# A change to a kernel

A Trainium2 kernel in raw Bass. Each change is traced through the code before it is run; then its result is given, and at the end why.

## The inputs

The reference program's inputs, by name, type and shape:

~~~text
x: float32 [1250, 1024]
src: int32 [21250]
dst: int32 [21250]
edge_weight: float32 [21250]
L0_gnn_bias: float32 [1024]
L1_gnn_rms_w: float32 [1024]
L1_gnn_W_down: float32 [1024, 256]
L1_gnn_Wl: float32 [256, 256]
L1_gnn_Wr: float32 [256, 256]
L1_gnn_att: float32 [4, 64]
L1_gnn_W_up: float32 [256, 1024]
L2_gnn_W: float32 [1024, 1024]
L2_gnn_b: float32 [1024]
L3_gnn_W_self0: float32 [1024, 1024]
L3_gnn_W_neigh0: float32 [1024, 1024]
L3_gnn_b0: float32 [1024]
L3_gnn_W_self1: float32 [1024, 1024]
L3_gnn_W_neigh1: float32 [1024, 1024]
L3_gnn_b1: float32 [1024]
~~~

## The kernel

This version passes the check below. Parts that the changes do not touch are left out, as marked.

~~~python
from contextlib import ExitStack
import concourse.bass as bass
from concourse import mybir
DT = mybir.dt
F32, F32R, I32 = DT.float32, DT.float32r, DT.int32
ALU = mybir.AluOpType
ACT = mybir.ActivationFunctionType
AX = mybir.AxisListType
P = 128
NODES, EDGES = 1250, 21250
FEAT, HID, HEADS = 1024, 256, 4
HEAD_DIM = HID // HEADS
BLOCKS = -(-NODES // P)
# ... lines 14 to 68 left out
def setup(nc, io, g, edge_fields):
    with ExitStack() as ctx:
# ... lines 71 to 124 left out
        def _(act):
            act.wait_ge(one_ready, 1)
            for part in range(2):
                nc.scalar.activation(g["counts_t"][:, part * BLOCKS // 2:(part + 1) * BLOCKS // 2, :],
                                     g["one"][:, :].unsqueeze(2).to_broadcast([P, BLOCKS // 2, ROWS]), ACT.Copy,
# ... lines 130 to 133 left out
        def _(dve):
# ... lines 135 to 189 left out
            nc.vector.tensor_tensor(cell_span[:, :], most[1][:, :], cell_first[:, :], ALU.subtract)\
# ... lines 191 to 203 left out
            nc.vector.tensor_tensor(g["part_sign"][:, 1:2], below[:, 2:3], g["part_sign"][:, 0:1], ALU.subtract)
# ... lines 205 to 231 left out
            nc.vector.tensor_tensor(edge_limits[:, SUBS:], edge_limits[:, SUBS:], edge_limits[:, 0:SUBS],
                                    ALU.subtract)
# ... lines 234 to 258 left out
def clear_weights(nc, g, part):
    span = slice(part * WEIGHT_BATCHES // 2, (part + 1) * WEIGHT_BATCHES // 2)
    return nc.scalar.activation(g["weights_held"][0:CELL_COLS, span, :],
                                g["one"][0:CELL_COLS, :].unsqueeze(2)
                                .to_broadcast([CELL_COLS, WEIGHT_BATCHES // 2, BATCH * P]), ACT.Copy, scale=0.0)
def load_table(nc, g, function):
    nc.scalar.activation(g["table_loaded"][:, :], g["one"][:, :], function)
def build_graph(nc, g, edge_fields, wt_d, w_hi, w_lo, xt_first, xt_d):
# ... lines 267 to 271 left out
    with nc.Fori(0, rounds), ExitStack() as ctx:
# ... lines 273 to 333 left out
        def _(dve):
            nc.vector.memset(ones[:, :].bitcast(F32), 1.0)
            nc.vector.tensor_scalar(src_high[:, :], fields[:, :, 1], 7, None, ALU.logical_shift_right)
            nc.vector.tensor_scalar(key, fields[:, :, 0], g["cell_base"][0:CELLS, :], float(BLOCKS),
                                    ALU.subtract, ALU.mult)
# ... lines 339 to 349 left out
            def make_hot(b):
                s, tiles = b % 2, slice(b * BATCH, (b + 1) * BATCH)
                for hot, held, width, ready in ((src_hot[s], edge_src, P, src_ready),
# ... lines 353 to 356 left out
                    elif b >= 2:
# ... lines 358 to 391 left out
        def _(act):
            load_table(nc, g, ACT.Copy)
            act.wait_ge(weight_turned, 2)
            nc.scalar.activation(edge_weight[:, :, :].rearrange("p g t -> p t g"),
                                 turn_ps[1][:, 0:2 * CELLS].rearrange("p (t g) -> p t g", t=2), ACT.Copy)\
                .then_inc(weight_kept, 1)
            act.wait_ge(weight_kept, 1)
            def weigh_hot(b):
# ... lines 400 to 403 left out
                for t in range(2 * BATCH):
                    last = nc.scalar.activation(src_weight[s][:, t, :], src_hot[s][:, t, :].bitcast(F32), ACT.Copy,
                                                scale=edge_weight[:, b * BATCH + t // 2, t % 2:t % 2 + 1])
                last.then_inc(weighted_ready, 1)
            def split_weights(k):
                act.wait_ge(raw_ready[k], 16)
                nc.scalar.activation(w_hi[:, k, :], w_lo[:, k, :].bitcast(F32), ACT.Copy)
# ... lines 411 to 480 left out
class WeightSplit:
# ... lines 482 to 496 left out
    def high(self, act, nc, blocks=None):
        for k in blocks or range(self.blocks):
            act.wait_ge(self.raw_ready[k % self.slots], 16 * (k // self.slots + 1))
            scale = 1.0 if self.scale is None else self.scale[:, k:k + 1]
            nc.scalar.activation(self.hi[:, k, :], self.raw[:, k % self.slots, :], ACT.Copy, scale=scale)\
                .then_inc(self.hi_ready, 1)
    def low(self, dve, nc):
        for k in range(self.blocks):
            dve.wait_ge(self.hi_ready, k + 1)
            scale = 1.0 if self.scale is None else self.scale[:, k:k + 1]
            nc.vector.scalar_tensor_tensor(out=self.lo[:, k, :], in0=self.raw[:, k % self.slots, :], scalar=scale,
                                           in1=self.hi[:, k, :].bitcast(F32), op0=ALU.mult,
                                           op1=ALU.subtract).then_inc(self.raw_free, 1)
# ... lines 510 to 521 left out
class Norm:
# ... lines 523 to 531 left out
    def program(self, dve, nc, out, x, n):
# ... lines 533 to 539 left out
        return nc.vector.tensor_scalar(out, x, self.mean_var[:, 0:1], self.rstd[:, :], ALU.subtract,
                                       ALU.mult)
def front_stage(nc, g, io, w_hi, w_lo, xt_first, x1_d, xl_d, xr_d, loop_d, best, summed, first_src, dst_wide):
    EARLY, CLEAR, LAST_FILL = BLOCKS - 3, 4, 48
    LAST_ROW = (BLOCKS - 1) * P
    with ExitStack() as ctx:
# ... lines 546 to 562 left out
        xr = [m.sb(f"xr_{part}", [P, 2, HID], F32R) for part in ("hi", "lo")]
# ... lines 564 to 574 left out
        xr_ps = m.ps("xr_ps", [P, HID])
        names = "rms_ready bias_ready w_lo_ready xt_hi_ready xt_lo_ready multiplied y_ps_free bias_added normed turned " \
                "squared yt_hi_ready yt_lo_ready down_whole down_ready down_turned dt_hi_ready dt_lo_ready " \
                "xl_whole xl_ready xr_hi_ready xr_lo_ready xr_ready xr_whole att_ready best_clear first_loaded last_scored"
# ... lines 579 to 587 left out
        def own_scores(engine, first, end, nodes=SUB):
# ... lines 589 to 606 left out
        def _(sp):
# ... lines 608 to 622 left out
            def store_heads(tile):
# ... lines 624 to 626 left out
                sp.wait_ge(s["xr_lo_ready"], tile + 1)
                for d, part in zip(xr_d, xr):
# ... lines 629 to 672 left out
        def _(pe):
# ... lines 674 to 685 left out
                    held, weight = ((xt_hi, w_hi), (xt_lo, w_hi), (xt_hi, w_lo))[part]
                    for a in range(0, FEAT, HALF):
                        last = nc.tensor.matmul(y_ps[:, a:a + HALF], held[u][:, k, :], weight[:, k, a:a + HALF],
                                                start=(n == 0), stop=(n == len(passes) - 1))
                if half == 1:
                    last.then_inc(s["multiplied"], 1)
            def turn(tile):
                pe.wait_ge(s["normed"], tile + 1)
                if tile >= 1:
                    pe.wait_ge(s["yt_lo_ready"], tile)
                for k in range(KB):
                    last = nc.tensor.transpose(yt_ps[:, k * P:(k + 1) * P], y[:, tile % 2, k * P:(k + 1) * P],
                                               g["ident"][:, :])
                last.then_inc(s["turned"], 1)
            def multiply_turned(tile):
                pe.wait_ge(s["yt_lo_ready"], tile + 1)
                pe.wait_ge(s["down_ready"], tile)
                product(nc, down_ps, yt_hi, yt_lo, w, width=HID).then_inc(s["down_whole"], 1)
            def turn_down(tile):
                pe.wait_ge(s["down_ready"], tile + 1)
                pe.wait_ge(s["dt_lo_ready"], tile)
                for k in range(KH):
                    last = nc.tensor.transpose(dt_ps[:, k * P:(k + 1) * P], down[:, k * P:(k + 1) * P],
                                               g["ident"][:, :])
                last.then_inc(s["down_turned"], 1)
            def multiply_down(tile):
                pe.wait_ge(s["dt_lo_ready"], tile + 1)
                pe.wait_ge(s["xr_ready"], tile)
                product(nc, xl_ps, dt_hi, dt_lo, left, width=HID)
                product(nc, xr_ps, dt_hi, dt_lo, right, width=HID).then_inc(s["xl_whole"], 1)
            for tile in range(BLOCKS + 2):
                if tile < BLOCKS:
                    multiply(tile, 0)
                if tile >= 2:
                    turn_down(tile - 2)
                if 1 <= tile <= BLOCKS:
                    turn(tile - 1)
                if tile < BLOCKS:
                    multiply(tile, 1)
                if tile >= 2:
                    multiply_down(tile - 2)
                if 1 <= tile <= BLOCKS:
                    multiply_turned(tile - 1)
            pe.wait_ge(s["y_ps_free"], BLOCKS)
            for _ in range(LAST_FILL):
                nc.tensor.matmul(y_ps[:, 0:PAIR], g["mask"][:, :],
                                 g["att_wide"][:, :, :].rearrange("p k e -> p (k e)"), start=True, stop=True)
        @block.scalar
        def _(act):
            def split_x(tile):
                u = tile % 2
                if tile >= 1:
                    act.wait_ge(xt_ready[u], 16 * ((tile + 1) // 2 if u else tile // 2))
                if tile >= 2:
                    act.wait_ge(s["multiplied"], tile - 1)
                nc.scalar.activation(xt_hi[u][:, :, :], xt[u][:, :, :], ACT.Copy)\
                    .then_inc(s["xt_hi_ready"], 1)
            def square_sum(tile):
                u = tile % 2
                act.wait_ge(s["normed"], tile + 1)
                if tile >= 2:
                    act.wait_ge(s["down_ready"], tile - 1)
                nc.scalar.activation(square[:, :], y[:, u, :], ACT.Square, accum_out=rms[:, u, 0:1])
                act.drain()
                nc.scalar.activation(rms[:, u, 1:2], rms[:, u, 0:1], ACT.Sqrt, scale=1.0 / FEAT,
                                     bias=g["rms_eps"][:, :]).then_inc(s["squared"], 1)
            def take_turned(tile):
                act.wait_ge(s["turned"], tile + 1)
                if tile >= 1:
                    act.wait_ge(s["down_whole"], tile)
                nc.scalar.activation(yt_hi[:, :, :].rearrange("p b n -> p (b n)"), yt_ps[:, :], ACT.Copy)\
                    .then_inc(s["yt_hi_ready"], 1)
            def take_down(tile):
                act.wait_ge(s["down_turned"], tile + 1)
                if tile >= 1:
                    act.wait_ge(s["xl_whole"], tile)
                nc.scalar.activation(dt_hi[:, :, :].rearrange("p b n -> p (b n)"), dt_ps[:, :], ACT.Copy)\
                    .then_inc(s["dt_hi_ready"], 1)
            def take_heads(tile):
                u = tile % 2
# ... lines 766 to 775 stand in the diff
            for tile in range(BLOCKS + 2):
                if tile >= 2:
                    take_heads(tile - 2)
                if tile < BLOCKS:
                    norm.root(act, nc, g, tile + 1)
                    square_sum(tile)
                if tile == 0:
                    act.wait_ge(s["rms_ready"], 16)
                    for split in (w, left, right):
                        split.high(act, nc)
                if tile == 0:
                    take_turned(0)
                if tile + 2 < BLOCKS:
                    split_x(tile + 2)
                if 1 <= tile <= BLOCKS:
                    take_down(tile - 1)
                if 1 <= tile < BLOCKS:
                    take_turned(tile)
            scores_stored(act, BLOCKS - 1)
            own_scores(act, EARLY * P // SUB, LAST_ROW // SUB)
            own_scores(act, LAST_ROW // SUB, LAST_ROW // SUB + 1, LAST_ROW % SUB)
            act.wait_ge(s["xr_whole"], BLOCKS)
            last_scores(act, 1)
            messages_stored(act, BLOCKS)
            own_messages(act, EARLY * P // SUB, SUBS, range(HEADS // 2, HEADS))
        @block.vector
        def _(dve):
            def split_x(tile):
                u = tile % 2
                dve.wait_ge(s["xt_hi_ready"], tile + 1)
                if tile >= 2:
                    dve.wait_ge(s["multiplied"], tile - 1)
                nc.vector.tensor_tensor(xt_lo[u][:, :, :], xt[u][:, :, :],
                                        xt_hi[u][:, :, :].bitcast(F32), ALU.subtract).then_inc(s["xt_lo_ready"], 1)
            def add_bias(tile):
                u = tile % 2
                dve.wait_ge(x_ready[u], 16 * (tile // 2 + 1))
                nc.vector.tensor_tensor(x[:, u, :], x[:, u, :], bias[:, :], ALU.add).then_inc(s["bias_added"], 1)
            def finish(tile):
                u = tile % 2
                dve.wait_ge(s["bias_added"], tile + 1)
                if tile >= 2:
                    dve.wait_ge(y_stored[u], 16 * (tile // 2))
                    dve.wait_ge(s["squared"], tile - 1)
                    dve.wait_ge(s["turned"], tile - 1)
                dve.wait_ge(s["multiplied"], tile + 1)
                nc.vector.tensor_tensor(y[:, u, :], y_ps[:, :], x[:, u, :], ALU.add).then_inc(s["y_ps_free"], 1)
                dve.drain()
                norm.program(dve, nc, y[:, u, :], y[:, u, :], tile + 1).then_inc(s["normed"], 1)
            def scale_down(tile):
                u = tile % 2
                dve.wait_ge(s["squared"], tile + 1)
                nc.vector.reciprocal(rms[:, u, 1:2], rms[:, u, 1:2])
                dve.drain()
                dve.wait_ge(s["down_whole"], tile + 1)
                if tile >= 1:
                    dve.wait_ge(s["down_turned"], tile)
                nc.vector.tensor_scalar(down[:, :], down_ps[:, :], rms[:, u, 1:2], None, ALU.mult)\
                    .then_inc(s["down_ready"], 1)
            def take_turned(tile):
                dve.wait_ge(s["yt_hi_ready"], tile + 1)
                nc.vector.tensor_tensor(yt_lo[:, :, :].rearrange("p b n -> p (b n)"), yt_ps[:, :],
                                        yt_hi[:, :, :].rearrange("p b n -> p (b n)").bitcast(F32),
                                        ALU.subtract).then_inc(s["yt_lo_ready"], 1)
            def take_down(tile):
                dve.wait_ge(s["dt_hi_ready"], tile + 1)
                nc.vector.tensor_tensor(dt_lo[:, :, :].rearrange("p b n -> p (b n)"), dt_ps[:, :],
                                        dt_hi[:, :, :].rearrange("p b n -> p (b n)").bitcast(F32),
# ... lines 844 to 855 stand in the diff
                dve.drain()
                nc.vector.tensor_tensor(loop_sum[:, :], loop_sum[:, :], att_row[:, :], ALU.mult)
                dve.drain()
                nc.vector.tensor_reduce(loop_score[:, u, :].rearrange("p (t k) -> p k t", t=2),
                                        loop_sum[:, :].rearrange("p (k t d) -> p k t d", k=KH, t=2),
                                        AX.X, ALU.add).then_inc(s["xr_whole"], 1)
            split_x(0)
            for k in range(KB):
                nc.vector.tensor_tensor(w_lo[:, k, :], w_lo[:, k, :].bitcast(F32), w_hi[:, k, :].bitcast(F32),
                                        ALU.subtract).then_inc(s["w_lo_ready"], 1)
            split_x(1)
            dve.wait_ge(s["bias_ready"], 16)
            add_bias(0)
# ... lines 869 to 877 stand in the diff
                        split.low(dve, nc)
                    dve.wait_ge(s["att_ready"], 16)
                    add_bias(1)
                    take_turned(0)
                if tile + 2 < BLOCKS:
                    split_x(tile + 2)
                    add_bias(tile + 2)
                if 1 <= tile <= BLOCKS:
                    take_down(tile - 1)
                if 1 <= tile < BLOCKS:
                    take_turned(tile)
                if tile == CLEAR:
                    nc.vector.memset(best[:, :, :], 0.0)
                    nc.vector.memset(summed[:, :, :, :], 1.0).then_inc(s["best_clear"], 1)
# ... lines 892 to 898 stand in the diff
    rounds = nc.values_load(g["rounds"][0:1, 1:2], min_val=1, max_val=ROUNDS)
    with nc.Fori(0, rounds) as again, ExitStack() as ctx:
        m = Memory(nc, ctx, "attention")
        def slots(name, shape, dtype=F32, n=2):
            return [m.sb(f"{name}{s}", shape, dtype) for s in range(n)]
        src = [first_src] + slots("src", [P, SUB_TILES], I32)
        dst = slots("dst", [P, SUB_TILES], I32, 3)
        xr = slots("xr", [P, HID], F32R, 3)
        got = slots("got", [P, SUB_TILES, HID], F32, 3)
        hot_t = slots("hot_t", [P, WINDOW], F32R, 3)
        scaled = slots("scaled", [P, KH * PAIR])
        bent = slots("bent", [P, KH * PAIR], F32, 3)
        bent_r = slots("bent_r", [P, KH * PAIR], F32R, 3)
        pair_max = slots("pair_max", [P, PAIRS_HELD, KH])
        new_max = m.sb("new_max", [P, KH])
        new_best = slots("new_best", [P, KH], F32R)
        fall = slots("fall", [P, KH])
        shift = slots("shift", [P, KH, 2], F32R)
        clamped = slots("clamped", [P, SUB_TILES, HEADS])
        keep = slots("keep", [SUB, HEADS])
        hot = slots("hot", [P, SUB_TILES + 1, SUB])
        weighted = slots("weighted", [P, SUB_TILES, HEADS, HEAD_DIM + 1])
        inverse = m.sb("inverse", [SUB, HEADS])
        mixed = slots("mixed", [SUB, HID])
        nothing = m.sb("nothing", [ROWS - SUB * SUBS, HID])
        message_ps = [m.ps(f"message_ps{s}", [P, KH, PAIR]) for s in range(2)]
        spread_ps = [m.ps(f"spread_ps{s}", [P, KH, PAIR]) for s in range(2)]
        score_ps = [m.ps(f"score_ps{s}", [P, SUB_TILES + 1, HEADS]) for s in range(2)]
        mix_ps = [m.ps(f"mix_ps{s}", [2 * SUB, HEADS, HEAD_DIM + 1]) for s in range(2)]
        cleared, nothing_made, nothing_stored = (m.sem(n) for n in "cleared nothing_made nothing_stored".split())
        src_ready, dst_ready, xr_ready, raw_ready = (
            m.sems(f"{n}_ready", k) for n, k in (("src", 3), ("dst", 3), ("xr", 3), ("raw", RAWS)))
        dst_wide_ready, w_high_ready, w_low_ready, next_loaded, ahead_loaded = (
            m.sem(n) for n in "dst_wide_ready w_high_ready w_low_ready next_loaded ahead_loaded".split())
        got_ready = [m.sems(f"got_ready{s}_", PAIRS_HELD) for s in range(3)]
        m.gathered = [sem for slot in got_ready for sem in slot]
        hot_t_ready, message_ready, scaled_ready, bent_ready, bent_r_ready, scored, maxed = (
            m.sem(n) for n in "hot_t_ready message_ready scaled_ready bent_ready bent_r_ready scored maxed".split())
        shift_ready, shifted, clamp_ready, exp_ready, keep_ready, hot_ready = (
            m.sem(n) for n in "shift_ready shifted clamp_ready exp_ready keep_ready hot_ready".split())
        weighed, mixed_in, out_ready = (m.sem(n) for n in "weighed mixed_in out_ready".split())
        mixed_stored = m.sems("mixed_stored")
        block = m.block(gpsimd_works=True)
        @block.sync
        def _(sp):
            def load(j):
                base = sp.value_load(g["edge_first"][0:1, j:j + 1], min_val=0, max_val=P * ROW_EDGES - GROUP)
                edge = sp.snap(base + again * WINDOW, min_val=0, max_val=EDGES_HELD - WINDOW)
                window = bass.ds(edge, WINDOW)
                if j >= 3:
                    sp.wait_ge(got_ready[j % 3][PAIRS_HELD - 1], 32 * (j // 3))
                if j >= 1:
                    sp.dma_start(src[j % 3][:, :], src_d[window].rearrange("(p t) -> p t", p=P))\
                        .then_inc(src_ready[j % 3], 16)
                    sp.wait_ge(hot_t_ready, j)
                    sp.dma_start(dst_wide[:, :], dst_d[window].partition_broadcast(P)).then_inc(dst_wide_ready, 16)
                if j >= 3:
                    sp.wait_ge(shifted, j - 2)
                else:
                    sp.wait_ge(cleared, j + 1)
                for part in range(2):
                    sp.dma_start(xr[j % 3][part * SUB:(part + 1) * SUB, :].bitcast(F32),
                                 xr_d[part][j * SUB:(j + 1) * SUB, :]).then_inc(xr_ready[j % 3], 16)
                if j >= 3:
                    sp.wait_ge(hot_ready, j - 2)
                sp.dma_start(dst[j % 3][:, :], dst_d[window].rearrange("(p t) -> p t", p=P))\
                    .then_inc(dst_ready[j % 3], 16)
            def fetch(k):
                if k >= RAWS:
                    sp.wait_ge(w_low_ready, k - RAWS + 1)
                sp.dma_start(fetched.raw[k % RAWS][:, :], fetched.rows[k]).then_inc(raw_ready[k % RAWS], 16)
            def load_next():
                base = sp.value_load(g["edge_first"][0:1, 0:1], min_val=0, max_val=P * ROW_EDGES - GROUP)
                edge = sp.snap(base + again * WINDOW + WINDOW, min_val=0, max_val=EDGES_HELD - WINDOW)
                window = bass.ds(edge, WINDOW)
                last = SUBS - 1 - (SUBS - 1) % 3
                sp.wait_ge(got_ready[0][PAIRS_HELD - 1], 32 * (last // 3 + 1))
                sp.dma_start(src[0][:, :], src_d[window].rearrange("(p t) -> p t", p=P)).then_inc(next_loaded, 16)
                sp.wait_ge(hot_t_ready, SUBS)
                sp.dma_start(dst_wide[:, :], dst_d[window].partition_broadcast(P)).then_inc(next_loaded, 16)
# ... lines 979 to 994 left out
            load(3)
            for j in range(4, SUBS):
                load(j)
                store(j - 4)
                for k, visit in enumerate(FETCH_VISITS):
                    if j == visit:
                        fetch(k)
                if j == AHEAD_VISIT:
                    load_ahead()
            load_next()
            for j in range(SUBS - 4, SUBS):
                store(j)
            sp.wait_ge(next_loaded, 32)
            sp.wait_ge(nothing_stored, 16)
            sp.wait_ge(ahead_loaded, 16 * (len(fetched.x) + len(fetched.mixed)))
            for r in range(RAWS):
                sp.wait_ge(raw_ready[r], 16 * (len(fetched.rows) // RAWS))
            for s in range(2):
                sp.wait_ge(mixed_stored[s], 16 * (SUBS // 2))
        @block.gpsimd
        def _(pool):
            for j in range(SUBS):
                s = j % 3
                if j >= 1:
                    pool.wait_ge(src_ready[s], 16 * (j // 3 + (1 if s else 0)))
                for t in range(SUB_TILES):
                    if 1 <= j <= 2 and t % 2 == 0:
                        pool.wait_ge(message_ready, (j - 1) * PAIRS_HELD + 1 + t // 2)
                    if j >= 3 and t % PAIRS_HELD == 0:
                        pool.wait_ge(weighed, 2 * (j - 3) + 1 + t // PAIRS_HELD)
                    pool.indirect_dma_start(got[s][:, t, :], None, xl_d,
                                            bass.IndirectOffsetOnAxis(src[s][:, t:t + 1], 0))\
                        .then_inc(got_ready[s][t // 2], 16)
        @block.tensor
        def _(pe):
            def messages(i):
                j, q, b = i // PAIRS_HELD, i % PAIRS_HELD, i % 2
                s = j % 3
                if i == 0:
                    pe.wait_ge(cleared, 1)
                if q == 0:
                    pe.wait_ge(xr_ready[s], 32 * (j // 3 + 1))
                    pe.wait_ge(hot_t_ready, j + 1)
                pe.wait_ge(got_ready[s][q], 32 * (j // 3 + 1))
                if i >= 2:
                    pe.wait_ge(bent_ready, i - 1)
                for u in range(2):
                    for k in range(KH):
                        nc.tensor.matmul(message_ps[b][:, k, u * P:(u + 1) * P],
                                         got[s][:, 2 * q + u, k * P:(k + 1) * P], g["ident"][:, :],
                                         is_transpose=True, start=(u == 0 and k == 0), stop=False,
                                         skip_group_check=True)
                for k in range(KH):
                    last = nc.tensor.matmul(message_ps[b][:, k, :], xr[s][:, k * P:(k + 1) * P],
                                            hot_t[s][:, q * PAIR:(q + 1) * PAIR], start=False,
                                            stop=(k == KH - 1), skip_group_check=True)
                last.then_inc(message_ready, 1)
            def score(i):
                j, q, b, c = i // PAIRS_HELD, i % PAIRS_HELD, i % 2, i % 3
                if i >= 2:
                    pe.wait_ge(maxed, i - 1)
                if q == 0 and j >= 2:
                    pe.wait_ge(clamp_ready, j - 1)
                    pe.wait_ge(keep_ready, j - 1)
                nc.tensor.matmul(spread_ps[b][:, :, :], g["mask"][:, :],
                                 hot_t[j % 3][:, q * PAIR:(q + 1) * PAIR].unsqueeze(1)
                                 .to_broadcast([P, KH, PAIR]), start=True, stop=False, skip_group_check=True)
                pe.wait_ge(bent_ready, i + 1)
                for u in range(2):
                    for k in range(KH):
                        nc.tensor.matmul(score_ps[j % 2][:, 2 * q + u, :],
                                         bent[c][:, k * PAIR + u * P:k * PAIR + (u + 1) * P],
                                         g["att_pick"][:, k, :], start=(q == 0 and u == 0 and k == 0),
                                         stop=False, skip_group_check=True)
                pe.wait_ge(bent_r_ready, i + 1)
                for k in range(KH):
                    last = nc.tensor.matmul(spread_ps[b][:, k, :], g["att_wide"][:, k, :],
                                            bent_r[c][:, k * PAIR:(k + 1) * PAIR], start=False,
                                            stop=(k == KH - 1), skip_group_check=True)
                last.then_inc(scored, 1)
# ... lines 1075 to 1083 stand in the diff
                                     skip_group_check=True)
                for t in range(2):
                    last = nc.tensor.matmul(score_ps[j % 2][0:SUB, SUB_TILES, t * KH:(t + 1) * KH],
                                            g["ident"][:, t * SUB:(t + 1) * SUB], fall[j % 2][:, :],
                                            start=False, stop=(t == 1), skip_group_check=True)
                last.then_inc(shifted, 1)
                if j >= 1:
                    mix(j - 1, range(MIX_END, SUB_TILES))
                else:
                    fill(6)
            def mix(j, tiles):
                for t in tiles:
                    if t % PAIRS_HELD == 0:
                        pe.wait_ge(weighed, 2 * j + t // PAIRS_HELD + 1)
                    if t == 0 and j >= 2:
                        pe.wait_ge(out_ready, j - 1)
                    last = nc.tensor.matmul(mix_ps[j % 2][:, :, :].rearrange("p h d -> p (h d)"),
                                            hot[j % 2][:, t:t + 2, :].rearrange("p t n -> p (t n)"),
                                            weighted[j % 2][:, t].rearrange("p h d -> p (h d)"), start=(t == 0),
                                            stop=(t == SUB_TILES - 1))
                    if t == SUB_TILES - 1:
                        last.then_inc(mixed_in, 1)
            def fill(n):
                for _ in range(n):
                    nc.tensor.matmul(mix_ps[1][:, :, :].rearrange("p h d -> p (h d)")[:, 0:PAIR],
                                     g["mask"][:, 0:2 * SUB], g["att_wide"][:, :, :].rearrange("p k e -> p (k e)"),
                                     start=True, stop=True)
            fill(FIRST_FILL)
            for i in range(LAST + PAIRS_HELD + 2):
                j, q = i // PAIRS_HELD, i % PAIRS_HELD
                if i < LAST:
                    messages(i)
                if q == 3 and 1 <= j <= SUBS:
                    take_shift(j - 1)
                if 2 <= i < LAST + 2:
                    score(i - 2)
                if q < 2 and 2 <= j <= SUBS:
                    mix(j - 2, [q])
                if q == 2 and 2 <= j <= SUBS:
                    mix(j - 2, range(2, MIX_MID))
                if q == 0 and j == SUBS + 1:
                    mix(j - 2, range(SUB_TILES))
                if j < 2:
                    fill(4)
            pe.wait_ge(bent_ready, LAST)
            for _ in range(LAST_FILL):
                nc.tensor.matmul(message_ps[0][:, 0, :], g["mask"][:, :],
                                 g["att_wide"][:, :, :].rearrange("p k e -> p (k e)"), start=True, stop=True)
        @block.scalar
        def _(act):
            load_table(nc, g, ACT.Exp)
            def scale(i):
                b = i % 2
                act.wait_ge(message_ready, i + 1)
                if i >= 2:
                    act.wait_ge(bent_ready, i - 1)
                nc.scalar.activation(scaled[b][:, :], message_ps[b][:, :, :].rearrange("p k e -> p (k e)"),
                                     ACT.Copy, scale=SLOPE).then_inc(scaled_ready, 1)
            def bend(i):
                c = i % 3
                act.wait_ge(bent_ready, i + 1)
                if i >= 3:
                    act.wait_ge(scored, i - 2)
                nc.scalar.activation(bent_r[c][:, :], bent[c][:, :], ACT.Copy).then_inc(bent_r_ready, 1)
            def exponentials(j):
                b = j % 2
                act.wait_ge(shifted, j + 1)
                if j >= 2:
                    act.wait_ge(out_ready, j - 1)
                nc.scalar.activation(keep[b][:, :].rearrange("p (k t) -> p t k", t=2),
                                     score_ps[b][0:SUB, SUB_TILES, :].rearrange("p (t k) -> p t k", t=2), ACT.Exp)\
                    .then_inc(keep_ready, 1)
                act.wait_ge(clamp_ready, j + 1)
                if j >= 2:
                    act.wait_ge(mixed_in, j - 1)
                nc.scalar.activation(weighted[b][:, :, :, HEAD_DIM], clamped[b][:, :, :], ACT.Exp)\
                    .then_inc(exp_ready, 1)
            def high(k):
                act.wait_ge(raw_ready[k % RAWS], 16 * (k // RAWS + 1))
                nc.scalar.activation(fetched.hi[k], fetched.raw[k % RAWS][:, :], ACT.Copy).then_inc(w_high_ready, 1)
            for i in range(LAST + PAIRS_HELD):
                j, q = i // PAIRS_HELD, i % PAIRS_HELD
# ... lines 1166 to 1174 left out
        def _(dve):
            def clear(s):
                nc.vector.memset(xr[s][:, :].bitcast(F32), 0.0).then_inc(cleared, 1)
# ... lines 1178 to 1194 left out
            def take_max(i):
                j, q = i // PAIRS_HELD, i % PAIRS_HELD
# ... lines 1197 to 1199 left out
            def take_best(j):
# ... lines 1201 to 1209 left out
                nc.vector.tensor_tensor(fall[b][:, :], best[:, j, :], now, ALU.subtract)
# ... lines 1211 to 1229 left out
            def weigh(j, half):
                b, tiles = j % 2, slice(half * PAIRS_HELD, (half + 1) * PAIRS_HELD)
                dve.wait_ge(exp_ready, j + 1)
                dve.wait_ge(hot_ready, j + 1)
                nc.vector.tensor_tensor(weighted[b][:, tiles, :, 0:HEAD_DIM].rearrange("p t h d -> p (t h) d"),
                                        got[j % 3][:, tiles, :].rearrange("p t (h d) -> p (t h) d", h=HEADS),
                                        weighted[b][:, tiles, :, HEAD_DIM:].rearrange("p t h d -> p (t h) d")
                                        .to_broadcast([P, PAIRS_HELD * HEADS, HEAD_DIM]), ALU.mult)\
# ... lines 1238 to 1257 left out
            def low(k):
                dve.wait_ge(w_high_ready, k + 1)
                nc.vector.tensor_tensor(fetched.lo[k], fetched.raw[k % RAWS][:, :], fetched.hi[k].bitcast(F32),
                                        ALU.subtract).then_inc(w_low_ready, 1)
# ... lines 1262 to 1271 left out
            for i in range(LAST + PAIRS_HELD + 2):
                j, q = i // PAIRS_HELD, i % PAIRS_HELD
# ... lines 1274 to 1310 left out
def layers_stage(nc, g, io, mixed_d, x1_d, x2_d, x3_d, self_d, hidden_d, out_d, fetched):
# ... lines 1312 to 1335 left out
    with ExitStack() as ctx:
# ... lines 1337 to 1493 left out
        def _(pe):
# ... lines 1495 to 1603 left out
            for phase in range(1, PHASES):
                for t in range(BLOCKS):
                    if (phase, t) == (LAST_SUM, LAST):
                        add_up_last()
                    elif phase in SUMS:
# ... lines 1609 to 1618 left out
        def _(act):
            load_table(nc, g, ACT.Sqrt)
            def weight_high(phase, k):
# ... lines 1622 to 1626 left out
                elif phase != GCN and k < KB - 1:
                    act.wait_ge(w_free, TURNED.index(phase - 1) * (KB - 1) + k + 1)
                elif phase != GCN:
                    act.wait_ge(multiplied, unit(phase, 0))
                nc.scalar.activation(w_hi[k], raw[r % RAWS], ACT.Copy).then_inc(w_high_ready, 1)
            def take_mixed(t):
# ... lines 1633 to 1635 left out
                nc.scalar.activation(mixed_hi[t % 2][:, :, :].rearrange("p b n -> p (b n)"), mixed_turn(t), ACT.Copy)\
                    .then_inc(mixed_high, 1)
            def take_turned(phase, t):
# ... lines 1639 to 1643 left out
                elif phase in TURNED:
                    act.wait_ge(multiplied, unit(phase, 0))
                nc.scalar.activation(hi[t], turn_ps[:, :], ACT.Copy).then_inc(turned_high, 1)
            def take_dense(phase, t):
# ... lines 1648 to 1650 left out
                nc.scalar.activation(hi[t], y_ps[n % 2][:, :], ACT.Copy, scale=scale).then_inc(dense_high, 1)
# ... lines 1652 to 1683 left out
        def _(dve):
            def weight_low(phase, k):
                r = raw_number(phase, k)
                dve.wait_ge(w_high_ready, r + 1)
                nc.vector.tensor_tensor(w_lo[k], raw[r % RAWS], w_hi[k].bitcast(F32), ALU.subtract)\
                    .then_inc(w_low_ready, 1)
            def take_mixed(t):
                dve.wait_ge(mixed_high, t + 1)
                nc.vector.tensor_tensor(mixed_lo[t % 2][:, :, :].rearrange("p b n -> p (b n)"), mixed_turn(t),
                                        mixed_hi[t % 2][:, :, :].rearrange("p b n -> p (b n)").bitcast(F32),
                                        ALU.subtract).then_inc(mixed_low, 1)
            def take_turned(phase, t):
                dve.wait_ge(turned_high, turn_number(phase, t) + 1)
                nc.vector.tensor_tensor(lo[t], turn_ps[:, :], hi[t].bitcast(F32), ALU.subtract).then_inc(turned_low, 1)
            def take_dense(phase, t):
# ... lines 1699 to 1701 left out
                nc.vector.scalar_tensor_tensor(out=lo[t], in0=y_ps[n % 2][:, :], scalar=scale, in1=hi[t].bitcast(F32),
                                               op0=ALU.mult, op1=ALU.subtract).then_inc(y_ps_free, 1)
# ... lines 1704 to 1771 left out
            def finish_last():
# ... lines 1773 to 1788 left out
                for h in range(2):
                    columns = slice(h * HALF, (h + 1) * HALF)
                    nc.vector.tensor_scalar(out[:, columns], out[:, columns], norm.mean_var[:, 0:1], norm.rstd[:, :],
                                            ALU.subtract, ALU.mult).then_inc(half_normed, 1)
# ... lines 1793 to 1813 left out
            for phase in range(1, PHASES):
                for t in range(BLOCKS):
# ... lines 1816 to 1821 left out
                    elif phase in (HIDDEN_SUM, LAST_SUM):
# ... lines 1823 to 1934 left out
~~~

## The check

Each version is built for the chip and then run in the instruction-level simulator with its race detector on. The run must end, and the outputs must be finite and agree with the reference within bounds. A version can fail by a data race, a semaphore race, a deadlock, NaN or inf, wrong values, a read of memory that it has not written, or a refusal by the build. The simulator fills memory that was never written with NaN and refuses most reads of bytes that still belong to an earlier tile.

## Change 1, to the kernel above

~~~diff
--- before.py
+++ after.py
@@ -766,10 +766,13 @@
                 act.wait_ge(s["xl_whole"], tile + 1)
                 if tile >= 2:
                     act.wait_ge(xr_stored[u], 48 * (tile // 2))
-                nc.scalar.activation(xr[0][:, u, :], xr_ps[:, :], ACT.Copy).then_inc(s["xr_hi_ready"], 1)
+                if tile < BLOCKS - 1:
+                    nc.scalar.activation(xr[0][:, u, :], xr_ps[:, :], ACT.Copy).then_inc(s["xr_hi_ready"], 1)
                 if tile >= 2:
                     act.wait_ge(xl_stored[u], 16 * (tile // 2))
                 nc.scalar.activation(xl[:, u, :], xl_ps[:, :], ACT.Copy).then_inc(s["xl_ready"], 1)
+                if tile == BLOCKS - 1:
+                    nc.scalar.activation(xr[0][:, u, :], xr_ps[:, :], ACT.Copy).then_inc(s["xr_hi_ready"], 1)
             split_x(0)
             load_table(nc, g, ACT.Sqrt)
             split_x(1)
@@ -844,12 +847,18 @@
                                         ALU.subtract).then_inc(s["dt_lo_ready"], 1)
             def take_heads(tile):
                 u = tile % 2
-                dve.wait_ge(s["xr_hi_ready"], tile + 1)
-                nc.vector.tensor_tensor(xr[1][:, u, :], xr_ps[:, :], xr[0][:, u, :].bitcast(F32), ALU.subtract)\
-                    .then_inc(s["xr_lo_ready"], 1)
+                if tile < BLOCKS - 1:
+                    dve.wait_ge(s["xr_hi_ready"], tile + 1)
+                if tile < BLOCKS - 1:
+                    nc.vector.tensor_tensor(xr[1][:, u, :], xr_ps[:, :], xr[0][:, u, :].bitcast(F32), ALU.subtract)\
+                        .then_inc(s["xr_lo_ready"], 1)
                 dve.wait_ge(s["xl_ready"], tile + 1)
                 nc.vector.tensor_tensor(loop_sum[:, :], xr_ps[:, :], xl[:, u, :], ALU.add)\
                     .then_inc(s["xr_ready"], 1)
+                if tile == BLOCKS - 1:
+                    dve.wait_ge(s["xr_hi_ready"], tile + 1)
+                    nc.vector.tensor_tensor(xr[1][:, u, :], xr_ps[:, :], xr[0][:, u, :].bitcast(F32), ALU.subtract)\
+                        .then_inc(s["xr_lo_ready"], 1)
                 dve.drain()
                 nc.vector.scalar_tensor_tensor(out=loop_sum[:, :], in0=loop_sum[:, :], scalar=SLOPE,
                                                in1=loop_sum[:, :], op0=ALU.mult, op1=ALU.max)
@@ -869,9 +878,11 @@
             for tile in range(BLOCKS + 2):
                 if tile < BLOCKS:
                     finish(tile)
+                if tile == BLOCKS - 1:
+                    scale_down(tile - 1)
                 if tile >= 2:
                     take_heads(tile - 2)
-                if 1 <= tile <= BLOCKS:
+                if 1 <= tile <= BLOCKS and tile != BLOCKS - 1:
                     scale_down(tile - 1)
                 if tile == 0:
                     for split in (w, left, right):
@@ -892,7 +903,7 @@
 def attention_stage(nc, g, src_d, dst_d, xl_d, xr_d, best, summed, x1_d, mixed_d, fetched, first_src, dst_wide):
     PAIRS_HELD = SUB_TILES // 2
     LAST = SUBS * PAIRS_HELD
-    MIX_MID, MIX_END, FIRST_FILL, LAST_FILL = 4, 7, 32, 24
+    MIX_MID, MIX_END, FIRST_FILL, LAST_FILL = 4, 8, 32, 24
     RAWS = len(fetched.raw)
     FETCH_VISITS, SPLIT_VISITS = (4, 4, 5, 5, 6, 8, 11, 14, 17, 19), (5, 8, 11, 14, 17)
     AHEAD_VISIT, AHEAD_NEEDS = 14, -(-len(fetched.mixed) * P // SUB)
@@ -1075,9 +1086,9 @@
             def take_shift(j):
                 pe.wait_ge(shift_ready, j + 1)
                 for t in range(SUB_TILES):
-                    if t == PAIRS_HELD and j >= 1:
-                        mix(j - 1, range(MIX_MID, MIX_END))
-                    elif t == PAIRS_HELD:
+                    if t and t % 2 == 0 and j >= 1:
+                        mix(j - 1, [MIX_MID + t // 2 - 1])
+                    elif t == PAIRS_HELD and j == 0:
                         fill(6)
                     nc.tensor.matmul(score_ps[j % 2][:, t, :], hot_t[j % 3][:, t * P:(t + 1) * P],
                                      shift[j % 2][:, :, :].rearrange("p k t -> p (k t)"), start=False, stop=False,
~~~

### Trace

1. The diff, hunk by hunk.
   - ACT `take_heads`: for tile `BLOCKS - 1` the `xl` copy (`xl_ps`, `xl_ready`) precedes the `xr[0]` copy (`xr_ps`, `xr_hi_ready`).
   - DVE `take_heads`: for that tile the `loop_sum` add (`xl_ready`, `xr_ready`) precedes the `xr[1]` subtract (`xr_hi_ready`, `xr_lo_ready`).
   - DVE main loop: at `tile == BLOCKS - 1`, `scale_down(tile - 1)` moves ahead of `take_heads(tile - 2)`. It touches `rms`, `down_ps`, `down`.
   - `MIX_END` goes from 7 to 8.
   - PE `take_shift`: mixes of the previous window become single tiles at even `t`. Banks are `mix_ps` and `score_ps`; the semaphores are `weighed` and `mixed_in`.

2. Constants. `BLOCKS = -(-1250 // 128)` = 10, so the changed tile is 9, slot u = 1, handled at loop trip 11. The moved `scale_down` is `scale_down(8)` at trip 9. The old guard ran it for trips 1 to 10. The new pair covers trip 9 once and the others once, so no call is lost or doubled.

3. ACT hunk, counts. For tiles 0 to 8 the order is unchanged. For tile 9 ACT waits `xl_whole` 10, `xr_stored[1]` at 192 and `xl_stored[1]` at 64, copies `xl`, then copies `xr[0]`. Each of `xl_ready` and `xr_hi_ready` still gets one increment, reaching 10. Does the later `xr[0]` copy lose the guard on its slot? `act.wait_ge(xr_stored[u], 48 * (tile // 2))` still stands earlier on the same queue.

4. DVE hunk, data. Tile 9 waits `xl_ready` 10, adds `xr_ps` and `xl` into `loop_sum`, increments `xr_ready`, waits `xr_hi_ready` 10, then subtracts into `xr[1]`. Is `xr[1]` overwritten before its old store finished? `xr_hi_ready` 10 follows ACT's `xr_stored` wait. Is `xr[0]` read before it is written? The same wait closes that. The next in-place use of `loop_sum` comes after `dve.drain()`, which follows both instructions.

5. Can PE overwrite `xr_ps` early? `xr_ready` now rises before the subtract has read `xr_ps`. The consumer is `pe.wait_ge(s["xr_ready"], tile)` in `multiply_down(tile)`. Value 10 would release `multiply_down(10)`, but the loop ends at trip 11 with `multiply_down(9)`, which needs 9. The `LAST_FILL` matmuls write `y_ps`. The store path prints `sp.wait_ge(s["xr_lo_ready"], tile + 1)`, so it cannot take a half-made `xr` pair.

6. A cycle between ACT and DVE at tile 9? ACT's two copies wait on nothing from DVE's tile 9, so `xl_ready` and `xr_hi_ready` both arrive. DVE waits in the order in which ACT produces. No cycle.

7. PSUM bank sharing at tile 9. After `xl_ready`, DVE's add reads `xr_ps` while ACT's next instruction, the `xr[0]` copy, also reads `xr_ps`. Before the change, DVE reached `xr_ps` only after `xr_hi_ready`, while ACT had moved on to `xl_ps`. The Trainium skill's PSUM page says that a ScalarE read and a VectorE read of one bank and quadrant at the same time raise `PSUM_COLLISION`. On silicon this pair is therefore unsafe. As a memory race it is read against read, with no write and no changed value. Whether the check counts two reads as a bank conflict is not shown.

8. Does passing code already overlap such reads? `exponentials` reads `score_ps[b]` on ACT after `shifted`, and raises `keep_ready`; the clamp on DVE reads `score_ps[b]` too. PE waits on both `clamp_ready` and `keep_ready`, which suggests that the two are not chained, but the clamp's own waits are left out. This is a hint only, and step 7 stays open as the main risk.

9. DVE reorder at trip 9: `finish(9)`, `scale_down(8)`, `take_heads(7)`. `scale_down(8)` needs `squared` 9, `down_whole` 9 and `down_turned` 8.
   - `squared` 9 comes from ACT trip 8, `square_sum(8)`, before any tile-7 heads.
   - `down_turned` 8 comes from `turn_down(7)` in PE trip 9, which needs `down_ready` 8 from DVE trip 8 and `dt_lo_ready` 7.
   - `down_whole` 9 comes from `multiply_turned(8)`, last in PE trip 9. Ahead of it, `multiply_down(7)` needs `xr_ready` 7, raised by `take_heads(6)` at DVE trip 8, and `dt_lo_ready` 8, from `take_down(7)` at DVE trip 8. `multiply_turned(8)` itself needs `yt_lo_ready` 9, from `take_turned(8)` at DVE trip 8.
   None of these depends on DVE's `take_heads(7)`, so the move cannot wait on itself.

10. What does `take_heads(7)` being later delay? `multiply_down(8)` at PE trip 10 needs `xr_ready` 8, raised after `scale_down(8)` at DVE trip 9. ACT's `square_sum(9)` needs `down_ready` 8, already raised. `down` is rewritten only after `down_turned` 8. The reciprocal on `rms[:, 0, 1:2]` keeps its `dve.drain()` before use.

11. Mix coverage. `mix` stops and increments `mixed_in` only at `t == SUB_TILES - 1`. Steps `q` 0 and 1 issue tiles 0 and 1, and `q == 2` issues 2 and 3. The new loop issues `MIX_MID + t // 2 - 1`: t = 2 gives 4, t = 4 gives 5, t = 6 gives 6. Then the tail is `range(8, SUB_TILES)`. Is tile 7 skipped? It is issued at t = 8 only if `SUB_TILES` exceeds 8. With 8, tile 7 vanishes and `mixed_in` never rises, which would hang `exponentials`.

12. `SUB_TILES` is left out. The two-part `xr` load fits `SUB` = 63, and 1250 nodes need 20 subs. The 21250 edges are about 1062 per sub on average. A window of 1024 would be too small for that, while ten tiles give 1280. With ten, t = 2, 4, 6, 8 gives tiles 4 to 7 and the tail gives 8 and 9: each once, in order. The new constant 8 fits exactly that count, and the old split 4 to 6 then 7 to 9 is even. Ten is an inference, and the skip of step 11 is unlikely.

13. With ten tiles, `PAIRS_HELD` is 5. Tile 5, now issued at t = 4, waits `weighed` 2(j-1) + 2. That depends on `shifted` j, raised by the previous `take_shift`, and on window j-1 work. It does not need the `shifted` increment at the end of this call. Earlier the same wait stood at t = 5, also before that increment. Sub 0 skips the mixes and keeps `fill(6)` at t = 5. The final sub's mixing by `range(SUB_TILES)` is untouched.

14. Accumulation across the interleave. The mixes write `mix_ps`, with `start` only at t = 0; the shifts write `score_ps` without `start`. These are separate tensors, and `messages`, `score` and `fill` put no new start into the open `mix_ps` group: `fill` in `take_shift` runs only for j = 0, and the loop's `fill(4)` only for j < 2. Sums keep their tile order.

15. Weighing. Semaphore counts, slot guards and accumulation order hold. The riskiest new access is DVE's `xr_ps` read beside ACT's `xr_ps` copy at tile 9. Its data are closed by `xl_whole` 10, and the later subtract by `dve.wait_ge(s["xr_hi_ready"], tile + 1)`, but the bank overlap itself is not closed. If the detector counts read against read, that is the first failure; a skipped tile 7 comes second. The likelier forecast is a pass, with a bank conflict as the main alternative.

Verdict before the run: it passes the check (chance of passing: 60 in 100).

### Result

The version failed with a data race.

~~~text
PsumBankConflict: PSUM bank conflict (core 0): DVE READ(front_xr_ps) and the earlier Activation READ(front_xr_ps) both use PSUM bank 7, partitions 0-31, and nothing orders them: the earlier instruction is Activation instruction #300 and engine DVE is only synchronized with Activation instructions through #299.
Prior Instruction I-3295 : ACT Activation out=[dt.float32r@front_xr_hi_set+256:[[512, 128], [1, 256]]] in=[dt.float32@front_xr_ps_set:[[256, 128], [1, 256]], 0, 1, 0] func=ActivationFunctionType.Copy  update:S[front_xr_hi_ready]++1
Current Instruction I-3729 : DVE TensorTensor wait:S[front_xl_ready]>=10 out=[dt.float32@front_loop_sum_set:[[256, 128], [1, 256]]] in=[dt.float32@front_xr_ps_set:[[256, 128], [1, 256]], dt.float32@front_xl_set+256:[[512, 128], [1, 256]]] op=AluOpType.add  update:S[front_xr_ready]++1
~~~

## Trying a fix

Step 7 found it: ACT #300 is tile 9's `xr[0]` copy, while `front_xl_ready` >= 10 covers only #299, the `xl` copy. The repair must order the two bank 7 reads. An ACT wait on `xr_ready` 10 does so and keeps DVE's add ahead of its subtract.

~~~diff
--- before.py
+++ after.py
@@ -773,4 +773,5 @@
                 nc.scalar.activation(xl[:, u, :], xl_ps[:, :], ACT.Copy).then_inc(s["xl_ready"], 1)
                 if tile == BLOCKS - 1:
+                    act.wait_ge(s["xr_ready"], tile + 1)
                     nc.scalar.activation(xr[0][:, u, :], xr_ps[:, :], ACT.Copy).then_inc(s["xr_hi_ready"], 1)
             split_x(0)
~~~

DVE's add raises `xr_ready` to 10 on completion, so ACT's copy follows that read, and the subtract follows the copy through `xr_hi_ready` 10. The add needs only `xl_ready` 10, raised before ACT's new wait, so no cycle forms. No count or tile size changes. The remaining risk is a fault in the attention stage that this one hid, chiefly `MIX_END` 8 with the left-out `SUB_TILES`, which likely is ten. Chance of passing: 88 in 100.

The patched version passed the check.

The pass confirms that ordering the two `xr_ps` reads removes the conflict; the patched version was not run on a chip. The wait cures the fault and gives up only the overlap of those reads. Both swapped orders at tile 9 stay. A DVE wait on `xr_hi_ready` before the add would also order them, but would hold the add behind both ACT copies. Ten for `SUB_TILES` was a guess at a left-out line, and no hunk was tested alone.

## Why change 1 failed

The deciding rule is that a ScalarE read and a VectorE read of one PSUM bank and quadrant conflict when nothing orders them, even though neither writes. It comes from the message and from the Trainium skill's PSUM page.

Before the change, `dve.wait_ge(s["xr_hi_ready"], tile + 1)` stood ahead of both DVE reads of `xr_ps`, and ACT's next copy read `xl_ps`.

On a chip, reads that met would end with status 1004 and mostly wrong data.

The trace in hindsight. Step 7 found the very pair, then left it undecided: "Whether the check counts two reads as a bank conflict is not shown." The printed check indeed does not name bank conflicts, but the PSUM page cited in that step counts reads against reads as a hardware error, so the unordered pair should have weighed against a pass. Step 15 instead ranked a pass above it.

Step 4 closed the data side with `xr_hi_ready`, but that wait stands after the `loop_sum` add and cannot cover it. Step 6 showed only that no cycle exists.

Step 8 used `exponentials` and the clamp as a hint that such reads already overlap. That was no evidence: the clamp's own waits are not printed, and two waits on PE do not show that the two reads are unordered.

The second fault suspected, a skipped tile 7, lies in mixing lines that the patch leaves alone, and the patched version passes.

To carry over. When a PSUM access is moved across a semaphore increment or a wait, check whether every other engine's access to the same bank and quadrant is still ordered against the moved one, reads against reads included.
